# Rework of how the block-diagonal weights are cleared and placed, shared between the Scalar and Vector engines

A Trainium2 kernel in raw Bass, reviewed for correctness before it was run.

## The reference

~~~python
import numpy as np
import jax
import jax.numpy as jnp
def _softmax(x, axis=-1):
    return jax.nn.softmax(x, axis=axis)
def _gelu(x):
    return jax.nn.gelu(x, approximate=True)
def _silu(x):
    return jax.nn.silu(x)
def _sigmoid(x):
    return jax.nn.sigmoid(x)
def _layernorm(x, axis=-1, eps=1e-05):
    m = jnp.mean(x, axis=axis, keepdims=True)
    v = jnp.var(x, axis=axis, keepdims=True)
    return (x - m) / jnp.sqrt(v + eps)
def _scatter_add(tgt, idx, src, axis=0):
    return tgt.at[idx].add(src)
def _segment_sum(src, seg, n):
    return jax.ops.segment_sum(src, seg, n)
kernel_name = 'mk_cond_resid_d1_seqx_r4_102d6b'
def setup_inputs(seed: int=0):
    np.random.seed(seed)
    _w = jnp.asarray
    def _rec_inputs():
        import jax
        import jax.numpy as jnp
        _rk = jax.random.key(seed)
        x = -7.109e-05 + 0.9999 * jax.random.normal(jax.random.fold_in(_rk, 1), (64, 64, 512), jnp.float32)
        _lenS = 64 - jax.random.randint(jax.random.fold_in(_rk, 7), (64,), 0, max(1, 64 // 4) + 1, jnp.int32)
        _lenS2 = 64 - jax.random.randint(jax.random.fold_in(_rk, 8), (64,), 0, max(1, 64 // 4) + 1, jnp.int32)
        itok_B_1_198 = jax.random.randint(jax.random.fold_in(_rk, 11), (64,), 1, 199, jnp.int32)
        return (x, itok_B_1_198)
    x, itok_B_1_198 = _rec_inputs()
    def _L0_cond_setup():
        import jax, jax.numpy as jnp
        import numpy as np
        B, C, T = (128, 64, 512)
        S, D = (200, 64)
        key = jax.random.key(seed)
        k1, k2, k3 = jax.random.split(key, 3)
        x = jax.random.normal(k1, (B, C, T), dtype=jnp.float32)
        conditions = jax.random.randint(k2, (B,), 0, S, dtype=jnp.int64)
        weights = jax.random.normal(k3, (S, C, D), dtype=jnp.float32) / jnp.sqrt(jnp.float32(C))
        return {'x': x, 'conditions': conditions, 'weights': weights}
    _L0_cond_all = _L0_cond_setup()
    _L0_cond_in = {k: v for k, v in _L0_cond_all.items() if k in ('weights',)}
    del _L0_cond_all
    return {'x': x, 'itok_B_1_198': itok_B_1_198, 'L0_cond_weights': _L0_cond_in['weights']}
def reference(x, itok_B_1_198, L0_cond_weights):
    import jax
    import jax.numpy as jnp
    def _L0_cond_ref(x, conditions, weights):
        import jax, jax.numpy as jnp
        import numpy as np
        B, C, T = (128, 64, 512)
        S, D = (200, 64)
        w = weights[conditions]
        return jnp.einsum('bct,bcd->bdt', x, w)
    x = x + _L0_cond_ref(x, itok_B_1_198, L0_cond_weights)
    return x
_drawn_inputs = setup_inputs
def setup_inputs(seed=0):
    import zlib
    import numpy as np
    out = dict(_drawn_inputs(seed))
    spreads = {}
    factors = {}
    for name, (base, spread) in spreads.items():
        noise = np.random.default_rng([zlib.crc32(name.encode()), seed]).standard_normal(out[name].shape)
        drawn = base * np.exp(spread * noise) if base else spread * noise
        out[name] = jnp.asarray(drawn.astype(out[name].dtype))
    for name, factor in factors.items():
        out[name] = (out[name] * factor).astype(out[name].dtype)
    return out
~~~

## The kernel before

This version passed the check below.

~~~python
import concourse.bass as bass
from concourse import mybir
from contextlib import ExitStack
PAIR = 2
def conditioned_residual_kernel(nc: bass.Bass, x: bass.AP, conditions: bass.AP, table: bass.AP, out: bass.AP):
    fp32 = mybir.dt.float32
    i32 = mybir.dt.int32
    ALU = mybir.AluOpType
    P, PAIRS, T = x.shape
    C = D = P // PAIR
    Q = 32
    K = C // Q
    TURNS = PAIRS // 4
    SETS = 2
    LAST = TURNS - 1
    TILED = TURNS // 2
    ctx = ExitStack()
    with ctx:
        def sbuf(name, shape, dtype):
            return ctx.enter_context(nc.sbuf_tensor(name, shape, dtype))
        def semaphore(name):
            return ctx.enter_context(nc.semaphore(name))
        x_sb = sbuf("x_sb", [P, PAIRS, T], fp32)
        y_sb = sbuf("y_sb", [P, PAIRS, T], fp32)
        condition = sbuf("condition", [1, PAIR, Q], i32)
        row_along = sbuf("row_along", [1, PAIR, K, Q], fp32)
        one = sbuf("one", [1, 1], fp32)
        piece = sbuf("piece", [P, K], fp32)
        table_row = sbuf("table_row", [P, 1], i32)
        gathered = sbuf("gathered", [P, D * Q], fp32)
        w_all = sbuf("w_all", [P, D, PAIRS], fp32)
        w_diag = sbuf("w_diag", [P, PAIRS - 4 * TILED, PAIR * D], fp32)
        product = [[ctx.enter_context(nc.psum_tensor(f"product{s}_{h}", [P, 2, T], fp32)) for h in range(PAIR)]
                   for s in range(SETS)]
        x_loaded = [semaphore(f"x_loaded{turn}") for turn in range(TURNS)]
        condition_loaded = semaphore("condition_loaded")
        one_set = semaphore("one_set")
        rows_along = semaphore("rows_along")
        rows_spread = semaphore("rows_spread")
        pieces_set = semaphore("pieces_set")
        rows_known = semaphore("rows_known")
        w_gathered = semaphore("w_gathered")
        identity_added = semaphore("identity_added")
        w_ready = semaphore("w_ready")
        w_zeroed = semaphore("w_zeroed")
        w_placed = semaphore("w_placed")
        multiplied = semaphore("multiplied")
        moved_by_act = semaphore("moved_by_act")
        moved_by_dve = semaphore("moved_by_dve")
        stored = semaphore("stored")
        block = ctx.enter_context(nc.Block())
        def halves(h):
            return slice(h * C, (h + 1) * C)
        def pairs_of(turn):
            return slice(4 * turn, 4 * turn + 4)
        def round_of(turn, j):
            return slice(4 * turn + 2 * j, 4 * turn + 2 * j + 2)
        @block.sync
        def _(sp):
            for turn in range(TURNS):
                sp.dma_start(x_sb[:, pairs_of(turn), :], x[:, pairs_of(turn), :]).then_inc(x_loaded[turn], 16)
            for turn in range(LAST):
                sp.wait_ge(moved_by_act, turn + 1)
                sp.wait_ge(moved_by_dve, turn + 1)
                sp.dma_start(out[:, pairs_of(turn), :], y_sb[:, pairs_of(turn), :]).then_inc(stored, 16)
            for j in range(2):
                sp.wait_ge(moved_by_act, TURNS + j)
                sp.wait_ge(moved_by_dve, TURNS + j)
                sp.dma_start(out[:, round_of(LAST, j), :], y_sb[:, round_of(LAST, j), :]).then_inc(stored, 16)
            sp.wait_ge(stored, 16 * (TURNS + 1))
        @block.scalar
        def _(act):
            act.dma_start(condition[:, :, :], conditions).then_inc(condition_loaded, 16)
            for turn in range(TURNS):
                if turn < TILED:
                    later = slice(4 * turn, 4 * turn + 4)
                    act.wait_ge(w_ready, 1)
                    for h in range(PAIR):
                        nc.scalar.copy(w_diag[halves(h), later, h * D:(h + 1) * D],
                                       w_all[halves(h), :, pairs_of(TILED + turn)].rearrange("p d n -> p n d")
                                       ).then_inc(w_placed, 1)
                if turn < LAST:
                    act.wait_ge(multiplied, turn + 1)
                    nc.scalar.copy(y_sb[:, 4 * turn:4 * turn + 2, :], product[turn % SETS][0][:, :, :]
                                   ).then_inc(moved_by_act, 1)
            for j in range(2):
                act.wait_ge(multiplied, TURNS + j)
                nc.scalar.copy(y_sb[:, 4 * LAST + 2 * j, :], product[LAST % SETS][j][:, 0, :]).then_inc(moved_by_act, 1)
        @block.gpsimd
        def _(pool):
            for q in range(P // Q):
                nc.gpsimd.memset(piece[q * Q:(q + 1) * Q, 0:1], float(1 - q % K)).then_inc(pieces_set, 1)
            pool.wait_ge(pieces_set, 2 * (P // Q))
            nc.gpsimd.memset(w_diag[halves(1), :, 0:D], 0.0).then_inc(w_zeroed, 1)
            pool.wait_ge(rows_known, 1)
            nc.gpsimd.indirect_dma_start(gathered[:, :], None, table,
                                         bass.IndirectOffsetOnAxis(ap=table_row[:, 0:1], axis=0)
                                         ).then_inc(w_gathered, 16)
        @block.tensor
        def _(pe):
            pe.wait_ge(one_set, 1)
            pe.wait_ge(rows_along, K)
            nc.tensor.matmul(product[0][0][:, 0, 0:1], row_along[:, :, :, :].rearrange("one h k n -> one (h k n)"),
                             one[:, :], start=True, stop=True).then_inc(rows_spread, 1)
            pe.wait_ge(w_ready, 1)
            for turn in range(TURNS):
                pe.wait_ge(x_loaded[turn], 16)
                if turn >= SETS:
                    pe.wait_ge(moved_by_act, turn - SETS + 1)
                    pe.wait_ge(moved_by_dve, turn - SETS + 1)
                if turn == TILED:
                    pe.wait_ge(w_zeroed, 2)
                if turn >= TILED:
                    pe.wait_ge(w_placed, PAIR * (turn - TILED + 1))
                for j in range(2):
                    for g in range(2):
                        n = 4 * turn + 2 * j + g
                        if turn >= TILED:
                            product_of = nc.tensor.matmul(product[turn % SETS][j][:, g, :], w_diag[:, n - 4 * TILED, :],
                                                          x_sb[:, n, :], start=True, stop=True)
                            continue
                        for h in range(PAIR):
                            product_of = nc.tensor.matmul(product[turn % SETS][h][halves(g), j, :],
                                                          w_all[halves(h), :, n], x_sb[halves(h), n, :],
                                                          start=True, stop=True)
                    if turn == LAST or j == 1:
                        product_of.then_inc(multiplied, 1)
        @block.vector
        def _(dve):
            nc.vector.memset(w_diag[halves(0), :, D:PAIR * D], 0.0).then_inc(w_zeroed, 1)
            nc.vector.memset(one[:, :], 1.0).then_inc(one_set, 1)
            for q in range(P // Q):
                nc.vector.memset(piece[q * Q:(q + 1) * Q, 1:2], float(q % K)).then_inc(pieces_set, 1)
            dve.wait_ge(condition_loaded, 16)
            for k in range(K):
                nc.vector.tensor_scalar(row_along[:, :, k, :], condition[:, :, :], float(K), float(k), ALU.mult, ALU.add
                                        ).then_inc(rows_along, 1)
            dve.wait_ge(rows_spread, 1)
            nc.vector.tensor_copy(table_row[:, :], product[0][0][:, 0, 0:1]).then_inc(rows_known, 1)
            dve.wait_ge(w_gathered, 16)
            diagonal = bass.AP(gathered, 0, [[D * Q, P], [Q + 1, Q], [Q * Q, K]])
            nc.vector.tensor_tensor(diagonal, diagonal, piece[:, :].unsqueeze(1).to_broadcast([P, Q, K]), ALU.add
                                    ).then_inc(identity_added, 1)
            dve.wait_ge(identity_added, 1)
            nc.vector.transpose(w_all[:, :, :], gathered[:, :].rearrange("p (d c) -> p d c", d=D)
                                ).then_inc(w_ready, 1)
            for turn in range(LAST):
                dve.wait_ge(multiplied, turn + 1)
                nc.vector.tensor_copy(y_sb[:, 4 * turn + 2:4 * turn + 4, :], product[turn % SETS][1][:, :, :]
                                      ).then_inc(moved_by_dve, 1)
            for j in range(2):
                dve.wait_ge(multiplied, TURNS + j)
                nc.vector.tensor_copy(y_sb[:, 4 * LAST + 2 * j + 1, :], product[LAST % SETS][j][:, 1, :]
                                      ).then_inc(moved_by_dve, 1)
def kernel(x, itok_B_1_198, L0_cond_weights):
    import numpy as np
    import concourse.bacc as bacc
    from concourse.bass_utils import run_bass_kernel_spmd
    nc = bacc.Bacc("TRN2", target_bir_lowering=False, num_devices=1)
    B, C, T = x.shape
    S, _, D = L0_cond_weights.shape
    Q = 32
    x_laid = np.asarray(x).reshape(B // PAIR, PAIR, C, T).transpose(1, 2, 0, 3).reshape(PAIR * C, B // PAIR, T)
    table = np.asarray(L0_cond_weights).reshape(S, C // Q, Q, D).transpose(0, 1, 3, 2).reshape(S * (C // Q), D * Q)
    arrays = {"x": np.ascontiguousarray(x_laid),
              "conditions": np.ascontiguousarray(np.asarray(itok_B_1_198).reshape(1, B // PAIR, PAIR).transpose(0, 2, 1)),
              "weights": np.ascontiguousarray(table)}
    args = [nc.dram_tensor(name, a.shape, mybir.dt.from_np(a.dtype), kind="ExternalInput").ap()
            for name, a in arrays.items()]
    out = nc.dram_tensor("out", x_laid.shape, mybir.dt.float32, kind="ExternalOutput").ap()
    conditioned_residual_kernel(nc, *args, out)
    result = run_bass_kernel_spmd(nc, [arrays], core_ids=[0])
    laid = np.asarray(result.results[0]["out"])
    tiled = laid[:, :B // 4].reshape(2, D, B // 16, PAIR, 2, T).transpose(2, 4, 0, 3, 1, 5).reshape(B // 2, D, T)
    whole = laid[:, B // 4:].reshape(PAIR, D, B // 4, T).transpose(2, 0, 1, 3).reshape(B // 2, D, T)
    return np.concatenate([tiled, whole])
~~~

## The change

The second half of the turns multiplies by 128x128 block-diagonal weights held in `w_diag`. The change moves the clearing of the off-diagonal blocks onto the Scalar engine, which copies a broadcast zero column while it waits for the weights. It splits the placing of the diagonal blocks, with Scalar taking partitions 0–63 and Vector partitions 64–127, each with its own semaphore. GpSimd is left with only its share of the `piece` constants and the gather, so the gather no longer sits behind a large memset.

~~~diff
--- before.py
+++ after.py
@@ -24,8 +24,9 @@
         y_sb = sbuf("y_sb", [P, PAIRS, T], fp32)
         condition = sbuf("condition", [1, PAIR, Q], i32)
         row_along = sbuf("row_along", [1, PAIR, K, Q], fp32)
         one = sbuf("one", [1, 1], fp32)
+        zero = sbuf("zero", [P, 1], fp32)
         piece = sbuf("piece", [P, K], fp32)
         table_row = sbuf("table_row", [P, 1], i32)
         gathered = sbuf("gathered", [P, D * Q], fp32)
         w_all = sbuf("w_all", [P, D, PAIRS], fp32)
@@ -34,17 +35,19 @@
                    for s in range(SETS)]
         x_loaded = [semaphore(f"x_loaded{turn}") for turn in range(TURNS)]
         condition_loaded = semaphore("condition_loaded")
         one_set = semaphore("one_set")
+        zero_set = semaphore("zero_set")
         rows_along = semaphore("rows_along")
         rows_spread = semaphore("rows_spread")
         pieces_set = semaphore("pieces_set")
         rows_known = semaphore("rows_known")
         w_gathered = semaphore("w_gathered")
         identity_added = semaphore("identity_added")
         w_ready = semaphore("w_ready")
         w_zeroed = semaphore("w_zeroed")
-        w_placed = semaphore("w_placed")
+        w_placed_by_act = semaphore("w_placed_by_act")
+        w_placed_by_dve = semaphore("w_placed_by_dve")
         multiplied = semaphore("multiplied")
         moved_by_act = semaphore("moved_by_act")
         moved_by_dve = semaphore("moved_by_dve")
         stored = semaphore("stored")
@@ -70,16 +73,19 @@
             sp.wait_ge(stored, 16 * (TURNS + 1))
         @block.scalar
         def _(act):
             act.dma_start(condition[:, :, :], conditions).then_inc(condition_loaded, 16)
+            act.wait_ge(zero_set, 1)
+            for h in range(PAIR):
+                nc.scalar.copy(w_diag[halves(h), :, (1 - h) * D:(2 - h) * D],
+                               zero[halves(h), :].unsqueeze(2).to_broadcast([C, PAIRS - 4 * TILED, D])
+                               ).then_inc(w_zeroed, 1)
+            act.wait_ge(w_ready, 1)
             for turn in range(TURNS):
                 if turn < TILED:
-                    later = slice(4 * turn, 4 * turn + 4)
-                    act.wait_ge(w_ready, 1)
-                    for h in range(PAIR):
-                        nc.scalar.copy(w_diag[halves(h), later, h * D:(h + 1) * D],
-                                       w_all[halves(h), :, pairs_of(TILED + turn)].rearrange("p d n -> p n d")
-                                       ).then_inc(w_placed, 1)
+                    nc.scalar.copy(w_diag[halves(0), pairs_of(turn), 0:D],
+                                   w_all[halves(0), :, pairs_of(TILED + turn)].rearrange("p d n -> p n d")
+                                   ).then_inc(w_placed_by_act, 1)
                 if turn < LAST:
                     act.wait_ge(multiplied, turn + 1)
                     nc.scalar.copy(y_sb[:, 4 * turn:4 * turn + 2, :], product[turn % SETS][0][:, :, :]
                                    ).then_inc(moved_by_act, 1)
@@ -89,10 +95,8 @@
         @block.gpsimd
         def _(pool):
             for q in range(P // Q):
                 nc.gpsimd.memset(piece[q * Q:(q + 1) * Q, 0:1], float(1 - q % K)).then_inc(pieces_set, 1)
-            pool.wait_ge(pieces_set, 2 * (P // Q))
-            nc.gpsimd.memset(w_diag[halves(1), :, 0:D], 0.0).then_inc(w_zeroed, 1)
             pool.wait_ge(rows_known, 1)
             nc.gpsimd.indirect_dma_start(gathered[:, :], None, table,
                                          bass.IndirectOffsetOnAxis(ap=table_row[:, 0:1], axis=0)
                                          ).then_inc(w_gathered, 16)
@@ -110,9 +114,10 @@
                     pe.wait_ge(moved_by_dve, turn - SETS + 1)
                 if turn == TILED:
                     pe.wait_ge(w_zeroed, 2)
                 if turn >= TILED:
-                    pe.wait_ge(w_placed, PAIR * (turn - TILED + 1))
+                    pe.wait_ge(w_placed_by_act, turn - TILED + 1)
+                    pe.wait_ge(w_placed_by_dve, turn - TILED + 1)
                 for j in range(2):
                     for g in range(2):
                         n = 4 * turn + 2 * j + g
                         if turn >= TILED:
@@ -126,9 +131,9 @@
                     if turn == LAST or j == 1:
                         product_of.then_inc(multiplied, 1)
         @block.vector
         def _(dve):
-            nc.vector.memset(w_diag[halves(0), :, D:PAIR * D], 0.0).then_inc(w_zeroed, 1)
+            nc.vector.memset(zero[:, :], 0.0).then_inc(zero_set, 1)
             nc.vector.memset(one[:, :], 1.0).then_inc(one_set, 1)
             for q in range(P // Q):
                 nc.vector.memset(piece[q * Q:(q + 1) * Q, 1:2], float(q % K)).then_inc(pieces_set, 1)
             dve.wait_ge(condition_loaded, 16)
@@ -143,9 +148,14 @@
                                     ).then_inc(identity_added, 1)
             dve.wait_ge(identity_added, 1)
             nc.vector.transpose(w_all[:, :, :], gathered[:, :].rearrange("p (d c) -> p d c", d=D)
                                 ).then_inc(w_ready, 1)
+            dve.wait_ge(w_ready, 1)
             for turn in range(LAST):
+                if turn < TILED:
+                    nc.vector.tensor_copy(w_diag[halves(1), pairs_of(turn), D:PAIR * D],
+                                          w_all[halves(1), :, pairs_of(TILED + turn)].rearrange("p d n -> p n d")
+                                          ).then_inc(w_placed_by_dve, 1)
                 dve.wait_ge(multiplied, turn + 1)
                 nc.vector.tensor_copy(y_sb[:, 4 * turn + 2:4 * turn + 4, :], product[turn % SETS][1][:, :, :]
                                       ).then_inc(moved_by_dve, 1)
             for j in range(2):
~~~

## The check

The check is the build for the chip, then a run in the instruction-level simulator with its race detector on. The run must end, and the outputs must be finite and agree with the reference within bounds. The ways it can end:

A. it passes
B. a data race: two accesses to the same memory (SBUF, PSUM or DRAM) that nothing orders, a PSUM bank conflict among them
C. a semaphore race: a wait that different increments can meet, or an increment or clear that is not ordered with a wait and can change what the wait sees
D. deadlock or hang: instructions wait on each other for ever, whether the build finds the cycle, the simulator stops, or the run times out
E. NaN or inf turns up in an output or on the way
F. wrong values: finite, but they differ from the reference by more than the check allows
G. a read of memory that was never written or still holds another tile's data, or an access out of bounds
H. the build refuses the kernel: no space, an operand or instruction that the hardware rules do not allow, or a check of the builder such as low-precision accumulation
I. the chip stops the program with an error

## The review, before the run

Sizes: P=128, PAIRS=32, T=512, C=D=64, Q=32, K=2, TURNS=8, TILED=4, LAST=7. `w_diag` is [128, 16, 128].

**`piece` (least trusted).**
- GpSimd writes column 0 with four memsets and Vector writes column 1 with four. Each increments `pieces_set`, eight in all.
- The reader is Vector's `nc.vector.tensor_tensor(diagonal, diagonal, piece[:, :]...)`.
- Before, `pool.wait_ge(pieces_set, 2 * (P // Q))` stood ahead of the gather. The chain was eight memsets complete, Pool's wait, gather, `w_gathered`, Vector.
- The change deletes that wait along with the `w_diag` memset. No line now waits on `pieces_set`.
- Before its read Vector waits on `condition_loaded`, `rows_spread` and `w_gathered`. None is incremented by a Pool memset.
- What remains is Pool program order: memset, `pool.wait_ge(rows_known, 1)`, `indirect_dma_start`. Issuing a DMA after a memset does not show that the memset has landed. The Trainium skill's GPSIMD Engine Reference says completion gates only what waits on the instruction's semaphore and does not hold back the next Pool instruction.
- `w_gathered` therefore carries the gather's completion but not that of the column 0 writes. Cross-engine write and read of `piece[:, 0:1]` are unordered.
- Column 1 is same-engine. It has a weak chain through `rows_along`, Tensor and `rows_spread` if Vector completes in order, but no wait of its own.
- In simulated time the memsets finish long before the gather, so the values should be right and nothing unwritten should be read. Only the race detector would object.
- The way out is a detector that treats a Pool-issued DMA as following completed Pool work. The kernel's own same-engine waits, `dve.wait_ge(identity_added, 1)` and the new `dve.wait_ge(w_ready, 1)`, suggest that program order is not credited as completion.

**`zero`.** Vector's memset increments `zero_set`, and Scalar waits for 1 before reading. Safe.

**`w_diag` zero blocks.** Scalar writes partitions 0–63 columns 64–127, and partitions 64–127 columns 0–63. That makes two increments of `w_zeroed`, and Tensor waits for 2 at turn 4. Safe.

**`w_diag` diagonal blocks.**
- Scalar writes partitions 0–63 columns 0–63, and Vector writes partitions 64–127 columns 64–127, four pairs per turn for turns 0–3.
- Each semaphore reaches 4, and Tensor waits for 1..4 on both at turns 4–7.
- The four regions are byte-disjoint, so no order among the writers is needed. Each slice is written once.

**`w_all`.** Vector's transpose increments `w_ready`. Scalar, Tensor and now Vector itself wait for it. Safe.

**Deadlock.** Scalar needs `zero_set`, which is Vector's first instruction, and then `w_ready`. Tensor's turn 7 needs the placements of turn 3, which follow only the moves of turn 2. No cycle.

**PSUM.** Four tensors of two banks fill all eight banks. Reuse still waits on `moved_by_act` and `moved_by_dve` at `turn - SETS + 1`. In the last turn Scalar and Vector read different banks. Unchanged.

**Counts.** `multiplied` reaches 9 and is waited to 9. Both moved semaphores reach 9. `stored` reaches 16·9 and is waited to that. Safe.

**Shapes and build.** `zero[halves(h), :].unsqueeze(2)` is [64,1,1], broadcast to [64,16,64]. Partition starts are 0 and 64. The large SBUF tensors take about 152 KiB per partition, so there is room.

**Numerics.** fp32 copies of the same values, and the output layout is untouched.

Chances: A 0.22, B 0.70, C 0.02, D 0.01, E 0.01, F 0.01, G 0.02, H 0.01, I 0.00.

Forecast: B.

## The result

The version failed with a data race.

~~~text
RaceCondition: Single-core race (core 0)
READ(piece) without proper synchronization with prior op WRITE(piece) which is Pool instruction #5, but this READ is only synchronized with Pool instructions through #4.
Prior Instruction I-119 :  PL Memset out=[dt.float32@piece_set:[[2, 32], [1, 1]]] mode=Const constant=1065353216  update:S[pieces_set]++1
Current Instruction I-224 : DVE TensorTensor wait:S[w_gathered]>=16 out=[dt.float32@gathered_set:[[2048, 128], [33, 32], [1024, 2]]] in=[dt.float32@gathered_set:[[2048, 128], [33, 32], [1024, 2]], dt.float32@piece_set:[[2, 128], [0, 32], [1, 2]]] op=AluOpType.add  update:S[identity_added]++1
~~~

## The repair

A later version passed the same check. Against the failing version:

~~~diff
--- before.py
+++ after.py
@@ -142,6 +142,7 @@
                                         ).then_inc(rows_along, 1)
             dve.wait_ge(rows_spread, 1)
             nc.vector.tensor_copy(table_row[:, :], product[0][0][:, 0, 0:1]).then_inc(rows_known, 1)
+            dve.wait_ge(pieces_set, 2 * (P // Q))
             dve.wait_ge(w_gathered, 16)
             diagonal = bass.AP(gathered, 0, [[D * Q, P], [Q + 1, Q], [Q * Q, K]])
             nc.vector.tensor_tensor(diagonal, diagonal, piece[:, :].unsqueeze(1).to_broadcast([P, Q, K]), ALU.add
~~~

## Why

The fault lies in the loss of the first of two lines that the change deleted from the GpSimd block. They were `pool.wait_ge(pieces_set, 2 * (P // Q))` and the `w_diag` memset that followed it. Clearing `w_diag` moved to the Scalar engine, and the wait went out along with the memset. The wait had a second duty, though: it was the only line in the kernel that waited on `pieces_set`.

`piece` has two writers. GpSimd fills column 0 with four memsets and Vector fills column 1 with four, each incrementing `pieces_set`, so it reaches 8. The reader is Vector's `tensor_tensor`, which adds `piece` to `diagonal`.

In the version before, the order ran through a chain. All eight memsets completed, GpSimd saw `pieces_set` at 8, it issued the gather, the gather raised `w_gathered`, and Vector waited for `w_gathered` at 16. Vector never waited on `pieces_set` itself but inherited the order through the gather.

After the change the first link is gone. GpSimd issues its memsets, waits for `rows_known`, and issues `indirect_dma_start`. Nothing between the memsets and the gather waits for one of those memsets to complete, so `w_gathered` no longer says anything about them. Vector's other waits, `condition_loaded` and `rows_spread`, are raised by a DMA on the Scalar queue and by Tensor, and neither follows from a GpSimd memset.

The tool message says this. The current instruction is the Vector `TensorTensor` with `wait:S[w_gathered]>=16`, and it reads `piece_set`. The prior one is a `PL Memset` on `piece_set` with `update:S[pieces_set]++1`, "Pool instruction #5", while the read is synchronized only "through #4". The constant 1065353216 is the bit pattern of 1.0, which `float(1 - q % K)` gives for q = 0 and q = 2. No wait separates one memset from the next. The number therefore fits q = 0, with the Pool instructions through #4 coming before the loop. That is an inference, since the message prints no start partition.

The repair adds one line, `dve.wait_ge(pieces_set, 2 * (P // Q))`, on Vector before the wait for `w_gathered`. The target is 8 and there are exactly 8 increments, so it can be met only when every memset of both engines has completed. The reader now waits on its writers directly. This cures the fault; it does not merely silence the check. It cannot hang: the four Vector memsets stand earlier in Vector's own code, and the four GpSimd memsets come first in the GpSimd block with no wait ahead of them.

The line stands after the instruction that raises `rows_known`, so the new wait does not hold back the gather. Putting the old wait back on GpSimd before the gather should also restore the chain (not run on this version).

The repair touches nothing else. The `zero` tile, the Scalar copies that clear `w_diag`, the split into `w_placed_by_act` and `w_placed_by_dve`, and the added `dve.wait_ge(w_ready, 1)` all stay as they were and pass.

The evidence does not settle whether column 1, written and read by Vector, would have been reported next had only column 0 been ordered. Nor does it show whether the unordered read would have returned wrong values.

## On a chip

Whether the fault is real on a chip is not shown: the GPSIMD Engine Reference in the Trainium skill says a Pool instruction's completion gates what waits on its semaphore and does not hold back the next Pool instruction, and here no line waits on `pieces_set`, but that does not show that Vector could read column 0 of `piece` early and add stale numbers to the diagonal. In practice the read comes after a condition load, a matmul and a gather, by which time four tiny memsets would very likely have landed; that is a judgement from the order of the code, and no chip run is shown.

## The review in hindsight

The review was right in letter, buffer and cause. The deciding step was to ask of the deleted wait what else hung on it: "The change deletes that wait along with the `w_diag` memset. No line now waits on `pieces_set`." It then listed every wait Vector makes before the read and found that none is raised by a GpSimd memset.

It also closed the tempting way out, that the gather comes later in GpSimd's program and so covers the memsets: "`w_gathered` therefore carries the gather's completion but not that of the column 0 writes." The message confirms this, since the reported instruction carries exactly that wait and is still called unsynchronized.

It held 0.22 for a pass in case the detector treated a Pool-issued DMA as following completed Pool work. The run shows that the detector does not. The review shows no real flaw on the failing path.

## What to carry to other kernels

When a change removes an instruction together with the wait in front of it, search for every other wait on that semaphore. If none is left, list the buffers whose writers increment it, and find for each reader a new chain of waits.
A DMA issued after a memset on the same engine, with no wait or explicit drain between them, does not carry the memset's completion, so the DMA's semaphore speaks for the DMA's own data and for what the engine had waited for or drained before issuing it, not for the memset. Where a reader depends on several writers, a wait by the reader itself for the full count does not depend on waits in the engines in between, but the count must still match the increments after every edit.
